# A change to a kernel

A Trainium2 kernel in raw Bass. Each change is traced through the code before it is run; then its result is given, and at the end why.

## The inputs

From the reference program:

~~~python
kernel_name = 'mk_prb_d1_jaxref_r4_77c3dc'
_drawn_inputs = setup_inputs
def setup_inputs(seed: int=0):
    np.random.seed(seed)
    _w = jnp.asarray
    def _L0_attn_setup():
        import jax, jax.numpy as jnp
        import numpy as np
        B, S, DIN, DIM = (1, 1024, 256, 256)
        NH, NKV = (16, 4)
        HD = DIM // NH
        GS = NH // NKV
        key = jax.random.key(seed)
        ks = jax.random.split(key, 5)
        def w(k, shape, fan_in):
            return jax.random.normal(k, shape, jnp.float32) * fan_in ** (-0.5)
        return {'x': jax.random.normal(ks[0], (B, S, DIN), jnp.float32), 'wq': w(ks[1], (DIM, DIN), DIN), 'wk': w(ks[2], (NKV * HD, DIN), DIN), 'wv': w(ks[3], (NKV * HD, DIN), DIN), 'wo': w(ks[4], (DIM, DIM), DIM)}
    _L0_attn_in = _L0_attn_setup()
    def _L0_ffn_setup():
        import jax, jax.numpy as jnp
        import numpy as np
        B, N, D = (4, 1024, 256)
        E, S, F = (16, 64, 512)
        DO = 256
        EPS = 1e-05
        def _layernorm(x, g, b):
            mu = jnp.mean(x, axis=-1, keepdims=True)
            var = jnp.mean(jnp.square(x - mu), axis=-1, keepdims=True)
            return (x - mu) * jax.lax.rsqrt(var + EPS) * g + b
        key = jax.random.key(seed)
        ks = jax.random.split(key, 8)
        d = {'x': jax.random.normal(ks[0], (B, N, D), dtype=jnp.float32), 'norm_g': jnp.ones((D,), jnp.float32), 'norm_b': jnp.zeros((D,), jnp.float32), 'slot_g': jnp.ones((D,), jnp.float32), 'slot_b': jnp.zeros((D,), jnp.float32), 'scale': jnp.ones((1,), jnp.float32), 'slot_embeds': jax.random.normal(ks[1], (E, S, D), jnp.float32) / np.sqrt(D), 'Wg': jax.random.normal(ks[2], (E, D, F), jnp.float32) * np.sqrt(2.0 / (D + F)), 'bg': jnp.zeros((E, F), jnp.float32), 'Wu': jax.random.normal(ks[3], (E, D, F), jnp.float32) * np.sqrt(2.0 / (D + F)), 'bu': jnp.zeros((E, F), jnp.float32), 'Wd': jax.random.normal(ks[4], (E, F, DO), jnp.float32) * np.sqrt(2.0 / (F + DO)), 'bd': jnp.zeros((E, DO), jnp.float32)}
        return d
    _L0_ffn_in = _L0_ffn_setup()
    _d = {'L0_attn_x': _L0_attn_in['x'], 'L0_attn_wq': _L0_attn_in['wq'], 'L0_attn_wk': _L0_attn_in['wk'], 'L0_attn_wv': _L0_attn_in['wv'], 'L0_attn_wo': _L0_attn_in['wo'], 'L0_ffn_norm_g': _L0_ffn_in['norm_g'], 'L0_ffn_norm_b': _L0_ffn_in['norm_b'], 'L0_ffn_slot_g': _L0_ffn_in['slot_g'], 'L0_ffn_slot_b': _L0_ffn_in['slot_b'], 'L0_ffn_scale': _L0_ffn_in['scale'], 'L0_ffn_slot_embeds': _L0_ffn_in['slot_embeds'], 'L0_ffn_Wg': _L0_ffn_in['Wg'], 'L0_ffn_bg': _L0_ffn_in['bg'], 'L0_ffn_Wu': _L0_ffn_in['Wu'], 'L0_ffn_bu': _L0_ffn_in['bu'], 'L0_ffn_Wd': _L0_ffn_in['Wd'], 'L0_ffn_bd': _L0_ffn_in['bd']}
    _x0 = _d['L0_attn_x']
    _d['L0_attn_x'] = jax.random.normal(jax.random.fold_in(jax.random.key(seed), 1), (4, 2048, 256), dtype=_x0.dtype)
    del _x0
    return _d
def setup_inputs(seed=0):
    import zlib
    import numpy as np
    out = dict(_drawn_inputs(seed))
    spreads = {'L0_ffn_norm_g': (1.0, 0.2),
     'L0_ffn_norm_b': (0.0, 0.1),
     'L0_ffn_slot_g': (1.0, 0.2),
     'L0_ffn_slot_b': (0.0, 0.1),
     'L0_ffn_bg': (0.0, 0.1),
     'L0_ffn_bu': (0.0, 0.1),
     'L0_ffn_bd': (0.0, 0.1)}
    factors = {}
    for name, (base, spread) in spreads.items():
        noise = np.random.default_rng([zlib.crc32(name.encode()), seed]).standard_normal(out[name].shape)
        drawn = base * np.exp(spread * noise) if base else spread * noise
        out[name] = jnp.asarray(drawn.astype(out[name].dtype))
    for name, factor in factors.items():
        out[name] = (out[name] * factor).astype(out[name].dtype)
    return out
~~~

## The kernel

This version passes the check below. Parts that the changes do not touch are left out, as marked.

~~~python
from contextlib import ExitStack
import concourse.bass as bass
from concourse import mybir
ALU = mybir.AluOpType
ACT = mybir.ActivationFunctionType
AX = mybir.AxisListType
F32 = mybir.dt.float32
BF16 = mybir.dt.bfloat16
F32R = mybir.dt.float32r
RMAX = bass.bass_isa.ReduceOp.max
P = 128
B, S, D = 4, 2048, 256
NH, NKV, HD = 16, 4, 16
GS = NH // NKV
# ... lines 15 to 20 left out
CH = 512
TPC = CH // P
CPB = S // CH
NCH = TOK // CH
# ... lines 25 to 29 left out
RG = 64
NRG = P // RG
HL = GS // NRG
VW = 32
# ... lines 34 to 42 left out
def wait_apart(eng, sem, value, passed):
    eng.wait_ge(sem, value)
    eng.sem_inc(passed, 1)
def prepare(nc, w, io):
    with ExitStack() as ctx:
# ... lines 48 to 55 left out
        bank = a.ps("bank", [P, 8, 512])
# ... lines 57 to 62 left out
        jobs.append(([(wq[:, m, k * P:(k + 1) * P], P, (k * DK + m) * P) for k in range(DK) for m in range(DK)],
                     w["wqT"][:, :, :].rearrange("p k n -> p (k n)"), P))
        jobs.append(([(wkv[:, k * P:(k + 1) * P], P, k * P) for k in range(DK)],
                     w["wkvT"][:, :, :].rearrange("p k n -> p (k n)"), P))
        jobs.append(([(wo[:, m, k * P:(k + 1) * P], P, (k * DK + m) * P) for k in range(DK) for m in range(DK)],
                     w["woT"][:, :, :].rearrange("p k n -> p (k n)"), P))
        jobs.append(([(bgr[:, f * P:(f + 1) * P], E, f * E) for f in range(F // P)],
                     w["bgT"][:, :, :].rearrange("p f e -> p (f e)"), P))
        jobs.append(([(bur[:, f * P:(f + 1) * P], E, f * E) for f in range(F // P)],
                     w["buT"][:, :, :].rearrange("p f e -> p (f e)"), P))
        jobs.append(([(gb[:, :], 2 * DK, 0)], w["gbT"][:, :], P))
        for k in range(DK):
            for h in range(SB // 4):
                jobs.append(([(se[:, 4 * h + j, k * P:(k + 1) * P], P, j * P) for j in range(4)],
                             w["seTh"][:, k, h * 512:(h + 1) * 512], P))
        with nc.Block() as block:
            @block.sync
            def _(sp):
# ... lines 81 to 92 left out
                for i, v in enumerate(("norm_g", "norm_b")):
# ... lines 94 to 97 left out
            def _(pool):
# ... lines 99 to 106 left out
                tri = w["causal"][:, CH - P:CH]
# ... lines 108 to 114 left out
            def _(dve):
# ... lines 116 to 140 left out
                for i, (parts, dest, _) in enumerate(jobs):
                    dve.wait_ge(turned, i + 1)
                    src = bank[:, i % 8, 0:dest.shape[1]]
                    if i == 0:
                        for k in range(DK):
                            for r in range(NRG):
                                ins = nc.vector.tensor_copy(
                                    w["wqT"][:, k, :].rearrange("p (g d r e) -> p r g e d", g=NKV, d=HD, r=NRG)[:, r],
                                    bank[:, 0, k * D:(k + 1) * D].rearrange("p (g e r d) -> p r g e d", g=NKV, r=NRG,
# ... lines 150 to 160 left out
            def _(pe):
                pe.wait_ge(made, 2)
                pe.wait_ge(loaded, 16 * (NLOAD + 1))
                for i, (parts, dest, _) in enumerate(jobs):
# ... lines 165 to 168 left out
                    for src, rows, col in parts:
                        last = nc.tensor.transpose(bank[:, i % 8, col:col + rows], src, ident[0:rows, 0:rows])
                    last.then_inc(turned, 1)
def project(nc, w, io, scr):
    with ExitStack() as ctx:
        a = Alloc(nc, ctx, "proj")
        passed = a.sem("passed")
# ... lines 176 to 179 left out
        xT = a.sb("xT", [P, 2, DK, CH])
        yT = a.sb("yT", [P, 2, DK, CH])
        part = a.sb("part", [P, 2, 3, 2, CH], F32R)
        vT = a.sb("vT", [64, CH])
        v = a.sb("v", [P, 2, NKV, TPC, VW])
        xTp = a.ps("xTp", [P, DK, CH])
        yTp = a.ps("yTp", [P, DK, CH])
        pj = a.ps("pj", [P, 3, CH])
# ... lines 188 to 203 left out
        rows = lambda s: slice(64, 128) if s == 2 else slice(0, 128)
# ... lines 205 to 213 left out
        with nc.Block() as block:
            @block.sync
            def _(sp):
# ... lines 217 to 220 left out
                def chunk(i, j, q):
                    sp.wait_ge(y_ready, i * TPC + TPC)
                    sp.dma_start(scr["y"][i], y[:, q]).then_inc(out[q], 16)
                    wait_apart(sp, low_ready, 3 * i + 6, passed)
                    for m in range(2):
                        sp.dma_start(scr["q_out"][i, m], part[:, q, m].bitcast(F32)).then_inc(out[q], 16)
                    sp.dma_start(scr["k_out"][i], part[64:128, q, 2].bitcast(F32)).then_inc(out[q], 16)
# ... lines 228 to 237 left out
            def _(dve):
# ... lines 239 to 241 left out
                def stats(r, i, j, q):
# ... lines 243 to 251 left out
                    wait_apart(dve, st_done[r], i * 2 * TPC + TPC, passed)
                    for t in range(TPC):
                        nc.vector.bn_aggr(mv[:, r, q, t, :], st[:, r, t, :]).then_inc(st_done[r], 1)
                def norm(r, i, j, q):
                    src, dst, ready = ((x, xn, xn_ready), (xn, y, y_ready))[r]
# ... lines 257 to 263 left out
                    for t in range(TPC):
                        nc.vector.tensor_scalar(dst[:, q, t], src[:, q, t], mv[:, r, q, t, 0:1],
                                                rs[:, r, q, t:t + 1], ALU.subtract, ALU.mult).then_inc(ready, 1)
                def splits(i, q):
                    for s in range(3):
                        dve.wait_ge(high_ready, 3 * i + s + 1)
                        r = rows(s)
                        nc.vector.tensor_tensor(part[r, q, s, 1, :], pj[r, s, :], part[r, q, s, 0, :].bitcast(F32),
# ... lines 272 to 288 left out
            def _(pool):
                def roots(r, i, q):
                    wait_apart(pool, st_done[r], i * 2 * TPC + 2 * TPC, passed)
# ... lines 292 to 305 left out
            def _(act):
# ... lines 307 to 320 left out
                def step(i, j, q):
# ... lines 322 to 324 left out
                    for s in range(3):
                        r = rows(s)
                        act.wait_ge(pj_ready, 3 * i + s + 1)
                        if s == 2:
                            act.wait_ge(vp_ready, i + 1)
                            nc.scalar.copy(vT[:, :], pj[0:64, 2, :]).then_inc(vT_ready, 1)
                        nc.scalar.copy(part[r, q, s, 0, :], pj[r, s, :]).then_inc(high_ready, 1)
                    if not known(i) or i + 1 <= LAST:
                        x_turned(i + 1, j + q, 1 - q)
                    for k in range(DK):
                        act.wait_ge(yT_ready, DK * (i + 2) + k + 1)
                        nc.scalar.activation(yT[:, q, k, :], yTp[:, k, :], ACT.Identity,
                                             scale=w["gbT"][:, k:k + 1],
                                             bias=w["gbT"][:, DK + k:DK + k + 1]).then_inc(yT_kept, 1)
                x_turned(0, 0, 0)
                steps(step, act)
                values(LAST, LAST % 2)
            @block.tensor
            def _(pe):
                def turn_x(i, q):
                    pe.wait_ge(xn_ready, i * TPC + 3 * TPC)
                    for k in range(DK):
                        pe.wait_ge(xT_kept, DK * i + k + 1)
                        for t in range(TPC):
                            last = nc.tensor.transpose(xTp[:, k, t * P:(t + 1) * P], xn[:, q, t, k * P:(k + 1) * P],
                                                       idn[:])
                        last.then_inc(xT_ready, 1)
                def turn_y(i, q):
                    pe.wait_ge(y_ready, i * TPC + TPC)
                    for k in range(DK):
                        pe.wait_ge(yT_kept, DK * i + k + 1)
                        for t in range(TPC):
                            last = nc.tensor.transpose(yTp[:, k, t * P:(t + 1) * P], y[:, q, t, k * P:(k + 1) * P],
                                                       idn[:])
                        last.then_inc(yT_ready, 1)
                def products(i, q):
                    pe.wait_ge(xT_kept, DK * i + 2 * DK)
                    for s in range(3):
                        pe.wait_ge(low_ready, 3 * i + s + 1)
                        for k in range(DK):
                            lhsT = w["wqT"][:, k, s * P:(s + 1) * P] if s < 2 else w["wkvT"][:, k, :]
                            last = nc.tensor.matmul(pj[:, s, :], lhsT, xT[:, q, k, :], start=(k == 0),
                                                    stop=(k == DK - 1))
                        last.then_inc(pj_ready, 1)
                def turn_v(i):
                    pe.wait_ge(v_ready, i + 1)
                    wait_apart(pe, vT_ready, i + 1, passed)
                    for t in range(TPC):
                        last = nc.tensor.transpose(vp[:, t, 0:64], vT[:, t * P:(t + 1) * P], idn[0:64, 0:64])
                    last.then_inc(vp_ready, 1)
                def step(i, j, q):
                    if not known(i) or i >= 1:
                        turn_v(i - 1)
                    products(i, q)
                    if not known(i) or i + 1 <= LAST:
                        turn_x(i + 1, 1 - q)
                    turn_y(i, q)
                turn_x(0, 0)
                steps(step, pe)
                turn_v(LAST)
def attend(nc, w, scr):
    def chunk_units(c):
        full = [(c, kb) for kb in range(TPC * c)]
        diag = [(c, TPC * c + i) for i in range(TPC)]
        if c == 0:
            return [diag[i] for i in (0, 3, 1, 2)]
        n = len(full) + TPC
        at = [(2 * i + 1) * n // (2 * TPC) for i in range(TPC)]
        rest = iter(full)
        return [diag[at.index(k)] if k in at else next(rest) for k in range(n)]
    UNITS = [u for c in range(CPB) for u in chunk_units(c)]
    NU = len(UNITS)
    NBG = B * NKV
    STEPS = NBG * NU
# ... lines 399 to 407 stand in the diff
        return [next(diag) if k in at else next(full) for k in range(n)]
    MAXES = [x for c in range(CPB) for pair in zip(chunk_maxes(c, 1), chunk_maxes(c, 0)) for x in pair]
    NM = len(MAXES)
# ... lines 411 to 417 stand in the diff
    NPR = 4
    FIRST_LOADS = {0: 1, 16: 2, 56: 3}
    first = [u for u in range(NU) if u == 0 or UNITS[u - 1][0] != UNITS[u][0]]
    final = [u for u in range(NU) if u == NU - 1 or UNITS[u + 1][0] != UNITS[u][0]]
    on_diag = [u for u, (c, kb) in enumerate(UNITS) if kb >= TPC * c]
    last_max = [max(n for n, x in enumerate(MAXES) if x[0] == c) + 1 for c in range(CPB)]
    ALL_STEPS = range(-LEAD, STEPS + C_LAG + 1)
    def unit(n):
        c, kb = UNITS[n % NU]
        return n // NU, c, kb, max(0, kb - TPC * c) * P
    def maxes_of(s):
        lo = MPS * (s + LEAD)
        return [k for k in range(lo, lo + MPS) if k < NBG * NM]
    def m_events(s):
        lo, hi = MPS * (s + LEAD), MPS * (s + LEAD + 1)
        return [(bg, c) for bg in range(NBG) for c in range(CPB) if lo < bg * NM + last_max[c] <= hi]
    def c_events(s, lag):
        n = s - lag
        return [(n // NU, UNITS[n % NU][0])] if 0 <= n < STEPS and n % NU in final else []
    def program(s):
        xs = [("x", k) for k in maxes_of(s)]
        ev = [("m",) + e for e in m_events(s - M_LAG)] + [("c",) + e for e in c_events(s, C_LAG)]
        if not 0 <= s < STEPS:
            st = [None] * GS
        else:
            st = [("s", s, h) for h in range(GS)]
        av = [("a", s - AV_LAG)] if 0 <= s - AV_LAG < STEPS else []
# ... lines 445 to 453 stand in the diff
        passed = a.sem("passed")
        qs = a.sb("qs", [P, NKV, CPB, HL * CH], F32R)
        ks = a.sb("ks", [P, NKV, S], F32R)
        v = a.sb("v", [P, NKV, TPB, VW])
        pr = a.sb("pr", [P, NPR, GS, CH])
        junk = a.sb("junk", [P, 2, CH], BF16)
        mx = a.sb("mx", [P, 2, ROWS, CPB])
        nm = a.sb("nm", [P, ROWS])
        nml = a.sb("nml", [P, NRG, 2, HL * TPC], F32R)
        mrow = a.sb("mrow", [2 * ROWS, CPB, P], F32R)
        cT = a.sb("cT", [P, 2, CH])
        rz = a.sb("rz", [P, TPC, GS])
        cn = a.sb("cn", [P, CPB, TPC, GS * HD])
        ring = a.ps("ring", [P, NBANK, CH])
        acc = a.ps("acc", [P, CH])
        sem = a.sem
        loaded = [sem(f"loaded{g}") for g in range(NKV)]
        zeroed = [sem(f"zeroed{g}") for g in range(NKV)]
        m_rows = [sem(f"m_rows{c}") for c in range(CPB)]
        c_out = [sem(f"c_out{c}") for c in range(CPB)]
        ones_set = [sem(f"ones_set{g}") for g in range(NKV)]
        nm_max = sem("nm_max")
        (sT_ready, exp_done, mask_done, pv_done, mb_ready, mb_used, m_step, nm_ready,
         cT_ready, rz_ready) = (
            sem(n) for n in ("sT_ready", "exp_done", "mask_done", "pv_done", "mb_ready",
# ... lines 479 to 491 stand in the diff
                def load(b, g):
                    for j in range(len(Q_PART)):
                        for rg in range(NRG):
                            r = slice(RG * rg + HD * j, RG * rg + HD * (j + 1))
                            if b == 0 and HD * j >= 32:
                                sp.wait_ge(zeroed[g], 2 * NRG)
                            sp.dma_start(qs[r, g].bitcast(F32), scr["q_in"][b, Q_PART[j], g, rg]).then_inc(loaded[g], 16)
                            sp.dma_start(ks[r, g].bitcast(F32), scr["k_in"][b, K_PART[j], g]).then_inc(loaded[g], 16)
                    sp.dma_start(v[:, g].rearrange("p (c t) w -> p c (t w)", c=CPB),
                                 scr["v_in"][b, :, g]).then_inc(loaded[g], 16)
                def load_first(g):
                    load(0, g)
                    for rg in range(NRG):
                        for hl in range(2):
                            row = RG * rg + KR + hl
                            sp.dma_start(ks[row:row + 1, g, :].bitcast(F32),
                                         w["ones"][0:S // 64, :].bitcast(F32)).then_inc(ones_set[g], 16)
                load_first(0)
                for s in ALL_STEPS:
                    if s in FIRST_LOADS:
                        load_first(FIRST_LOADS[s])
                    for e in program(s):
                        if e[0] == "m":
                            _, bg, c = e
                            sp.wait_ge(mb_used, turn[e] + 1)
                            for rg in range(NRG):
                                row = RG * rg + KR
                                sp.dma_start(qs[row:row + 2, bg % NKV, c, :].bitcast(F32),
                                             mrow[rg * ROWS:(rg + 1) * ROWS, c, :].bitcast(F32)).then_inc(m_rows[c], 16)
                        elif e[0] == "c":
                            _, bg, c = e
                            g = bg % NKV
                            sp.wait_ge(mb_used, turn[e] + 1)
                            sp.dma_start(scr["ctx_out"][bg // NKV, c, :, :, g * GS * HD:(g + 1) * GS * HD],
                                         cn[:, c]).then_inc(c_out[c], 16)
                    bg = (s - AV_LAG) // NU
                    if s >= NU and (s - AV_LAG) % NU == 0 and bg + NKV - 1 < NBG:
                        sp.wait_ge(pv_done, bg * NU)
                        load((bg - 1) // NKV + 1, (bg - 1) % NKV)
                for c in range(CPB):
                    sp.wait_ge(c_out[c], 16 * NBG)
            @block.gpsimd
            def _(pool):
                for g in range(1, NKV):
                    for rg in range(NRG):
                        r = slice(RG * rg + 32, RG * (rg + 1))
                        nc.gpsimd.memset(qs[r, g].bitcast(F32), 0.0).then_inc(zeroed[g], 1)
                        nc.gpsimd.memset(ks[r, g].bitcast(F32), 0.0).then_inc(zeroed[g], 1)
                for g in range(1, NKV):
                    pool.wait_ge(zeroed[g], 2 * NRG)
                for s in ALL_STEPS:
                    if 0 <= s < STEPS and s % NU in on_diag:
                        bg, c, kb, off = unit(s)
                        wait_apart(pool, exp_done, GS * s + GS, passed)
                        blk = pr[:, s % NPR, :, off:off + P]
                        nc.gpsimd.affine_select(out=blk, in_=blk, compare_op=ALU.is_ge, fill=0.0, base=0,
                                                pattern=[[0, GS], [1, P]],
                                                channel_multiplier=-1).then_inc(mask_done, 1)
                    for bg, c in m_events(s):
                        m = bg * CPB + c
                        if m >= 1:
                            pool.wait_ge(mb_ready, turn["m", (m - 1) // CPB, (m - 1) % CPB] + 1)
                        pool.wait_ge(nm_max, m + 1)
                        by_group = nm[:].rearrange("p (r x) -> p r x", r=NRG)
                        nc.gpsimd.tensor_copy(nml[:, :, 0, :], by_group).then_inc(m_step, 1)
                        pool.wait_ge(m_step, m + 1)
                        nc.gpsimd.tensor_tensor(nml[:, :, 1, :], by_group, nml[:, :, 0, :].bitcast(F32),
                                                ALU.subtract).then_inc(nm_ready, 1)
            @block.scalar
            def _(act):
                for s in ALL_STEPS:
                    if 0 <= s < STEPS:
                        bg, c, kb, off = unit(s)
# ... lines 565 to 572 stand in the diff
                        act.wait_ge(pv_done, s - AV_LAG + 1)
                        if m >= 2:
                            act.wait_ge(rz_ready, m - 1)
                        nc.scalar.copy(cT[:, c % 2, :], acc[:, :]).then_inc(cT_ready, 1)
            @block.vector
            def _(dve):
                for rg in range(NRG):
# ... lines 580 to 614 stand in the diff
                            dve.wait_ge(rz_ready, bg * CPB + c + 1)
                            if bg >= 1:
                                dve.wait_ge(c_out[c], 16 * bg)
                            nc.vector.tensor_tensor(cn[:, c].rearrange("p t (h d) -> p t h d", h=GS),
# ... lines 619 to 631 stand in the diff
                    for e in program(s):
                        if e[0] == "s":
                            _, n, h = e
                            bg, c, kb, off = unit(n)
                            g, rg, hf = bg % NKV, h % NRG, h // NRG
                            if h == 0 and n % NU in first:
                                if bg < NKV and c == 0:
                                    pe.wait_ge(ones_set[g], 16 * 2 * NRG)
# ... lines 640 to 646 stand in the diff
                            k = e[1]
                            bg, (c, h, t, j) = k // NM, MAXES[k % NM]
                            g = bg % NKV
                            if k % NM == 0:
                                pe.wait_ge(loaded[g], 16 * NLD * (bg // NKV + 1))
                            wait_bank(pe, e)
# ... lines 653 to 665 stand in the diff
                            _, bg, c = e
# ... lines 667 to 673 stand in the diff
                            n = e[1]
                            bg, c, kb, off = unit(n)
                            pe.wait_ge(exp_done, GS * n + GS)
                            if n % NU in on_diag:
                                pe.wait_ge(mask_done, bg * len(on_diag) + on_diag.index(n % NU) + 1)
                            if n % NU in first and bg + c > 0:
                                pe.wait_ge(cT_ready, bg * CPB + c)
                            for h in range(GS):
                                last = nc.tensor.matmul(acc[VW * h:VW * (h + 1), off:CH], v[:, bg % NKV, kb, :],
                                                        pr[:, n % NPR, h, off:CH], start=(n % NU in first),
                                                        stop=(n % NU in final), skip_group_check=True)
                            last.then_inc(pv_done, 1)
def dispatch(nc, w, scr):
    HB = SB // 2
    with ExitStack() as ctx:
        a = Alloc(nc, ctx, "dis")
        passed = a.sem("passed")
        yT = a.sb("yT", [P, 2, DK, CH])
        yTh, yTl = a.sb("yTh", [P, CPB, DK, CH], F32R), a.sb("yTl", [P, CPB, DK, CH], F32R)
        y = a.sb("y", [P, TPB, D + 2])
        lg = a.sb("lg", [P, TPB, NS])
        e1 = a.sb("e1", [P, 2, NS])
        nr = a.sb("nr", [P, TPB])
        zr = a.sb("zr", [P, TPB])
        cm = a.sb("cm", [P, NS])
        ca = a.sb("ca", [P, NS])
        rz = a.sb("rz", [P, SB])
        sl = a.sb("sl", [P, HB, D])
        slT = a.sb("slT", [P, HB, DK, P])
        lp = a.ps("lp", [P, 4, 512])
        dp = a.ps("dp", [P, 4, 512])
        sem = a.sem
        yT_in = [sem(f"yT_in{c}") for c in range(CPB)]
        y_in = [sem(f"y_in{c}") for c in range(CPB)]
        e_out0, e_out1, z_out, s_out = (sem(n) for n in ("e_out0", "e_out1", "z_out", "s_out"))
        e_out = [e_out0, e_out1]
        (ones_set, lp_ready, lg_ready, nr_ready, cm_done, ca_ready, e1_ready, d_ready, rz_ready, sl_ready, slT_ready, slT_kept) = (
            sem(n) for n in ("ones_set", "lp_ready", "lg_ready", "nr_ready", "cm_done", "ca_ready", "e1_ready",
                             "d_ready", "rz_ready", "sl_ready", "slT_ready",
                             "slT_kept"))
        sub_v, sub_p = sem("sub_v"), sem("sub_p")
        yT_high, yT_split = sem("yT_high"), sem("yT_split")
        d_free = sem("d_free")
        credits = [(slT_kept, DK * SB), (ca_ready, 2), (e_out0, 16), (e_out1, 16),
                   (z_out, 16), (s_out, 16 * 2 * SB), (lg_ready, 2), (sub_p, TPB), (sub_v, TPB), (d_free, 1)]
        bank = lambda s: (lp if s < HB else dp)[:, s % HB, :]
        with nc.Block() as block:
            @block.sync
            def _(sp):
                for s, n in credits:
                    sp.sem_inc(s, n)
                def slots_out(b):
                    for s in range(SB):
                        sp.wait_ge(slT_kept, DK * (b * SB + SB + s + 1))
                        for k in range(DK):
                            sp.dma_start(scr["slot_out"][b, s, k],
                                         slT[:, s % HB, k, :].rearrange("p (e j) -> p e j", e=2)).then_inc(s_out, 16)
                def load_y(b, c, first):
                    if not first:
                        sp.wait_ge(d_free, 2 * TPB * (b - 1) + TPB + TPC * c + TPC + 1)
                    sp.dma_start(y[:, TPC * c:TPC * (c + 1), 0:D], scr["y_in"][b, c]).then_inc(y_in[c], 16)
                def batch(b, first):
                    for c in range(CPB):
                        if not (first and c < 2):
                            sp.wait_ge(yT_split, b * CPB + c - 1)
                        sp.dma_start(yT[:, c % 2], scr["yT_in"][b, c]).then_inc(yT_in[c], 16)
                    for c in range(CPB):
                        load_y(b, c, first)
                    if not first:
                        slots_out(b - 1)
                    for t in range(TPB):
                        sp.wait_ge(e1_ready, b * TPB + t + 1)
                        sp.dma_start(scr["e1"][b, t], e1[:, t % 2]).then_inc(e_out[t % 2], 16)
                    sp.dma_start(scr["zr"][b], zr[:, :]).then_inc(z_out, 16)
                batch(0, True)
# ... lines 749 to 756 left out
            def _(act):
                with act.Fori(0, B) as b:
# ... lines 759 to 777 left out
                    for s in range(SB):
# ... lines 779 to 783 left out
                        for k in range(DK):
                            nc.scalar.activation(slT[:, s % HB, k, :], bank(s)[:, k * P:(k + 1) * P], ACT.Identity,
# ... lines 786 to 788 left out
            def _(dve):
                nc.vector.memset(y[:, :, D:D + 2], 1.0).then_inc(ones_set, 1)
                def less_max(b, hf, t):
                    h = slice(hf * 512, (hf + 1) * 512)
# ... lines 793 to 795 left out
                def slots(b, hf):
                    for s in range(hf * HB, (hf + 1) * HB):
# ... lines 798 to 801 left out
                        nc.vector.reciprocal(rz[:, s:s + 1], bank(s)[:, D:D + 1]).then_inc(rz_ready, 1)
# ... lines 803 to 805 left out
                        nc.vector.tensor_scalar(sl[:, s % HB, :], bank(s)[:, 0:D], rz[:, s:s + 1], None,
                                                ALU.mult).then_inc(sl_ready, 1)
                with dve.Fori(0, B) as b:
                    for t in range(TPB):
# ... lines 810 to 812 left out
                        nc.vector.tensor_reduce(nr[:, t:t + 1], lg[:, t, :], AX.X, ALU.max,
                                                negate=True).then_inc(nr_ready, 1)
# ... lines 815 to 825 left out
            def _(pool):
                with pool.Fori(0, B) as b:
                    pool.wait_ge(lg_ready, b * TPB + 2)
                    for c in range(CPB):
                        wait_apart(pool, yT_in[c], 16 * b + 16, passed)
                        nc.gpsimd.tensor_copy(yTh[:, c], yT[:, c % 2]).then_inc(yT_high, 1)
                        pool.wait_ge(yT_high, b * CPB + c + 1)
# ... lines 833 to 835 left out
                    for hf in range(2):
                        h = slice(hf * 512, (hf + 1) * 512)
                        pool.wait_ge(sub_p, (b + 1) * TPB + hf * (TPB // 2))
                        wait_apart(pool, cm_done, b * TPB + TPB, passed)
# ... lines 840 to 846 left out
            def _(pe):
                pe.wait_ge(ones_set, 1)
                with pe.Fori(0, B) as b:
                    pe.wait_ge(slT_kept, DK * (b * SB + HB))
                    for t in range(TPB):
                        if t % TPC == 0:
                            pe.wait_ge(yT_split, b * CPB + t // TPC + 1)
                        pe.wait_ge(lg_ready, b * TPB + t + 1)
                        for h in range(2):
                            for k in range(DK):
                                for lhs, rhs in ((yTh, "seTh"), (yTh, "seTl"), (yTl, "seTh")):
                                    last = nc.tensor.matmul(lp[:, 2 * (t % 2) + h, :],
                                                            lhs[:, t // TPC, k, (t % TPC) * P:(t % TPC + 1) * P],
                                                            w[rhs][:, k, h * 512:(h + 1) * 512],
                                                            start=(k == 0 and lhs is yTh and rhs == "seTh"),
                                                            stop=(k == DK - 1 and lhs is yTl))
                        last.then_inc(lp_ready, 1)
                    pe.wait_ge(lg_ready, b * TPB + TPB + 2)
                    pe.wait_ge(slT_kept, DK * (b * SB + SB))
                    for c in range(CPB):
                        pe.wait_ge(y_in[c], 16 * b + 16)
                    def turn(hf):
                        for s in range(hf * HB, (hf + 1) * HB):
                            pe.wait_ge(sl_ready, b * SB + s + 1)
                            for k in range(DK):
                                last = nc.tensor.transpose(bank(s)[:, k * P:(k + 1) * P], sl[:, s % HB, k * P:(k + 1) * P],
                                                           w["ident"][:])
                            last.then_inc(slT_ready, 1)
                    for hf in range(2):
                        for t in range(TPB):
                            if hf and t == 5:
                                turn(0)
                            pe.wait_ge(d_ready, (2 * b + hf) * TPB + t + 1)
                            for s in range(HB):
                                last = nc.tensor.matmul(bank(hf * HB + s)[:, 0:D + 1],
                                                        lg[:, t, (hf * HB + s) * P:(hf * HB + s + 1) * P],
                                                        y[:, t, 0:D + 1], start=(t == 0), stop=(t == TPB - 1))
                            last.then_inc(d_free, 1)
                    turn(1)
def experts(nc, w, io, scr):
    FB = F // P
    RB = B * SL // P
    NB = 4
    NGU, NDN = 3, 2
    with ExitStack() as ctx:
        a = Alloc(nc, ctx, "exp")
        wg, wu = a.sb("wg", [P, NB, DK, F]), a.sb("wu", [P, NB, DK, F])
        wd = a.sb("wd", [P, NB, FB, D])
# ... lines 895 to 908 left out
        with nc.Block() as block:
            @block.sync
            def _(sp):
                def load_gu(e):
# ... lines 913 to 915 left out
                    for dst, src in ((sl[:, q], scr["slot_in"][e]), (wg[:, q], io["Wg"][e]), (wu[:, q], io["Wu"][e])):
                        sp.dma_start(dst, src).then_inc(gu_in[q], 16)
                def load_down(e):
# ... lines 919 to 922 left out
                    for dst, src in ((wd[:, q], io["Wd"][e]), (bd[:, q], io["bd"][e].partition_broadcast(P))):
                        sp.dma_start(dst, src).then_inc(down_in[q], 16)
                def store(e):
                    sp.wait_ge(eo_ready, RB * (e + 1))
                    for b in range(B):
                        r = slice(SL * (b % 2), SL * (b % 2) + SL)
# ... lines 929 to 973 left out
            def _(pe):
                def gate_up(e):
                    q = e % NB
                    pe.wait_ge(gu_in[q], 16 * NGU * (e // NB + 1))
                    for half in range(FB // 2):
                        if e >= 1:
                            pe.wait_ge(h_ready, FB * (e - 1) + 2 * half + 2)
                        for f in (2 * half, 2 * half + 1):
                            for dst, wt in ((gp, wg), (up, wu)):
                                for k in range(DK):
                                    last = nc.tensor.matmul(dst[:, f, :], wt[:, q, k, f * P:(f + 1) * P], sl[:, q, k, :],
                                                            start=(k == 0), stop=(k == DK - 1))
                        last.then_inc(gu_ready, 1)
                def down(e):
# ... lines 988 to 991 left out
                    for r in range(RB):
                        for f in range(FB):
                            last = nc.tensor.matmul(op[:, e % 2, r, :], h[:, e % 2, f, r * P:(r + 1) * P],
                                                    wd[:, e % NB, f, :], start=(f == 0), stop=(f == FB - 1))
                    last.then_inc(o_ready, 1)
# ... lines 997 to 1001 left out
def combine(nc, w, io, scr):
    NB = 4
    with ExitStack() as ctx:
# ... lines 1005 to 1014 left out
        part = a.sb("part", [P, 2, D])
# ... lines 1016 to 1030 left out
        with nc.Block() as block:
# ... lines 1032 to 1071 left out
            def _(dve):
                with dve.Fori(0, B) as b:
                    for t in range(TPB + 1):
# ... lines 1075 to 1094 left out
                        if t > 0:
# ... lines 1096 to 1099 left out
                            nc.vector.scalar_tensor_tensor(out=part[:, q, :], in0=mp[:, q, 0:D],
# ... lines 1101 to 1104 left out
                            nc.vector.tensor_tensor(o[:, q, :], part[:, q, :], mp[:, q, D:2 * D],
# ... lines 1106 to 1118 left out
            def _(pe):
                pe.wait_ge(wo_split, 1)
                with pe.Fori(0, B) as b:
                    for t in range(TPB + 1):
                        if t < TPB:
# ... lines 1124 to 1131 left out
                            for k in range(DK):
                                last = nc.tensor.transpose(tp[:, q, 2, k * P:(k + 1) * P], c[:, t % NB, k * P:(k + 1) * P],
                                                           w["ident"][:])
                            last.then_inc(turned, 1)
                        if t > 0:
# ... lines 1137 to 1142 left out
                            for k in range(DK):
                                for lhs, rhs in ((ch, woh), (ch, wol), (cl, woh)):
                                    nc.tensor.matmul(mp[:, q, D:2 * D], lhs[:, q, k, :], rhs[:, k, :],
                                                     start=(k == 0 and rhs is woh and lhs is ch),
                                                     stop=(k == DK - 1 and lhs is cl))
                            pe.wait_ge(e1l_kept, n + 3)
                            for s in range(SB):
                                for lhs, rhs in ((e1h, eoh), (e1h, eol), (e1l, eoh)):
                                    last = nc.tensor.matmul(mp[:, q, 0:D], lhs[:, q, s, :], rhs[:, b, s, :],
                                                            start=(s == 0 and rhs is eoh and lhs is e1h),
                                                            stop=(s == SB - 1 and lhs is e1l))
                            last.then_inc(m_ready, 1)
def block_kernel(nc, x, wq, wk, wv, wo, norm_g, norm_b, slot_g, slot_b, scale, slot_embeds,
                 Wg, bg, Wu, bu, Wd, bd, out):
    def dram(name, shape, dt=F32):
        return nc.dram_tensor(name, shape, dt, kind="Internal").ap()
    q_d = dram("q_parts", [2, NCH, D, CH])
# ... lines 1160 to 1162 left out
    yT_d = dram("y_cols", [NCH, P, DK, CH])
# ... lines 1164 to 1177 left out
    scr = {
        "q_out": q_d.rearrange("a i (m p) t -> i m p a t", p=P),
        "q_in": q_d.rearrange("a (b c) (g d r e) t -> b a g r d c (e t)", g=NKV, d=HD, r=NRG, b=B),
        "k_out": k_d.rearrange("a p (i t) -> i p a t", t=CH),
# ... lines 1182 to 1194 left out
    with ExitStack() as ctx:
        a = Alloc(nc, ctx, "w")
        w = {
            "ident": a.sb("ident", [P, P]), "causal": a.sb("causal", [P, CH]),
# ... lines 1199 to 1213 left out
def kernel(**inputs):
# ... lines 1215 to 1220 left out
    for name in _INS:
        a = _np.ascontiguousarray(inputs[name])
        arrays[f"in_{name}_dram"] = a
        args.append(nc.dram_tensor(f"in_{name}_dram", a.shape, _mybir.dt.from_np(a.dtype), kind="ExternalInput").ap())
    for i, (shape, dtype) in enumerate(_OUTS):
        dt = _mybir.dt.from_np(_np.dtype(dtype))
        args.append(nc.dram_tensor(f"out_{i}_dram", shape, dt, kind="ExternalOutput").ap())
# ... lines 1228 to 1231 left out
~~~

## The check

Each version is built for the chip and then run in the instruction-level simulator with its race detector on. The run must end, and the outputs must be finite and agree with the reference within bounds. A version can fail by a data race, a semaphore race, a deadlock, NaN or inf, wrong values, a read of memory that it has not written, or a refusal by the build. The simulator fills memory that was never written with NaN and refuses most reads of bytes that still belong to an earlier tile.

## Change 1, to the kernel above

~~~diff
--- before.py
+++ after.py
@@ -399,9 +399,7 @@
     def chunk_maxes(c, rg):
         heads = [h for h in range(GS) if h % NRG == rg]
         full = [(c, h, t, j) for t in range(TPC) for h in heads for j in range(c)]
-        diag = [(c, h, t, c) for t in (3, 0, 2, 1) for h in heads]
-        if rg == 0:
-            diag = diag[len(diag) // 2:] + diag[:len(diag) // 2]
+        diag = [(c, h, t, c) for h in heads for t in (1, 3, 2, 0)]
         n = len(full) + len(diag)
         at = {(2 * i + 1) * n // (2 * len(diag)) for i in range(len(diag))}
         full, diag = iter(full), iter(diag)
@@ -411,7 +409,7 @@
     MPS = NM // NU
     NBANK = 7
     LEAD = 22
-    M_LAG = 2
+    M_LAG = 3
     AV_LAG = 2
     C_LAG = 4
     ROWS = GS * TPC
@@ -445,9 +443,34 @@
         xs = xs + [None] * (MPS - len(xs))
         out = [st[0], xs[0], st[1], xs[1]] + ev + [xs[2], st[2], st[3], xs[3]] + av
         return [e for e in out if e]
+    def width(e):
+        if e[0] == "s":
+            return CH - unit(e[1])[3]
+        if e[0] == "x":
+            c, h, t, j = MAXES[e[1] % NM]
+            return CH if j < c else (t + 1) * P
+        return P if e[0] == "m" else CH
+    def place(fills):
+        held = [[] for _ in range(NBANK)]
+        where, before, mates, part, taken = {}, {}, {}, [], 0
+        for n, e in enumerate(fills):
+            need = width(e)
+            half = e[0], {"s": lambda: (e[1], e[2] % NRG), "x": lambda: MAXES[e[1] % NM][1] % NRG}.get(e[0], lambda: n)()
+            part = [p for p in part if n - p[2] <= NEAR]
+            spot = next((p for p in part if p[3] == half and CH - p[1] >= need), None)
+            if spot is None:
+                spot = [taken % NBANK, 0, n, half]
+                part = [p for p in part if p[0] != spot[0]] + [spot]
+                taken += 1
+                before[e], held[spot[0]] = held[spot[0]], []
+            where[e] = spot[0], spot[1]
+            held[spot[0]].append(e)
+            mates[e] = held[spot[0]]
+            spot[1] += need
+        return where, before, {e: m[-1] for e, m in mates.items()}
+    NEAR = 4
     fills = [e for s in ALL_STEPS for e in program(s) if e[0] != "a"]
-    bank_of = {e: n % NBANK for n, e in enumerate(fills)}
-    before = {e: fills[n - NBANK] for n, e in enumerate(fills) if n >= NBANK}
+    where, before, last_mate = place(fills)
     turn = {e: n for n, e in enumerate(e for e in fills if e[0] != "s")}
     with ExitStack() as ctx:
         a = Alloc(nc, ctx, "att")
@@ -479,13 +502,15 @@
                              "mb_used", "m_step", "nm_ready", "cT_ready", "rz_ready"))
         NLD = NRG * (len(Q_PART) + len(K_PART)) + 1
         def wait_bank(pe, e):
-            if e in before:
-                kind = before[e][0]
-                if kind == "s":
-                    _, n, h = before[e]
-                    pe.wait_ge(exp_done, GS * n + h + 1)
-                else:
-                    pe.wait_ge(mb_used, turn[before[e]] + 1)
+            exps = [GS * x[1] + x[2] + 1 for x in before.get(e, ()) if x[0] == "s"]
+            rest = [turn[x] + 1 for x in before.get(e, ()) if x[0] != "s"]
+            if exps:
+                pe.wait_ge(exp_done, max(exps))
+            if rest:
+                pe.wait_ge(mb_used, max(rest))
+        def spot(e, rows=slice(0, P)):
+            bank, col = where[e]
+            return ring[rows, bank, col:col + width(e)]
         with nc.Block() as block:
             @block.sync
             def _(sp):
@@ -565,8 +590,8 @@
                         if s >= NPR:
                             act.wait_ge(pv_done, s - NPR + 1)
                         for h in range(GS):
-                            act.wait_ge(sT_ready, GS * s + h + 1)
-                            nc.scalar.activation(pr[:, s % NPR, h, off:CH], ring[:, bank_of["s", s, h], off:CH],
+                            act.wait_ge(sT_ready, GS * s + last_mate["s", s, h][2] + 1)
+                            nc.scalar.activation(pr[:, s % NPR, h, off:CH], spot(("s", s, h)),
                                                  ACT.Exp, scale=float(HD) ** -0.5).then_inc(exp_done, 1)
                     for bg, c in c_events(s, AV_LAG):
                         m = bg * CPB + c
@@ -580,35 +605,47 @@
                     r = slice(RG * rg + 32, RG * (rg + 1))
                     nc.vector.memset(qs[r, 0].bitcast(F32), 0.0).then_inc(zeroed[0], 1)
                     nc.vector.memset(ks[r, 0].bitcast(F32), 0.0).then_inc(zeroed[0], 1)
+                def row_maxes(s):
+                    for bg, c in m_events(s):
+                        m = bg * CPB + c
+                        dve.wait_ge(mb_used, turn["x", maxes_of(s)[-1]] + 1)
+                        if m >= 1:
+                            dve.wait_ge(nm_ready, m)
+                        nc.vector.tensor_reduce(nm[:], mx[:, c % 2, :, 0:c + 1], AX.X, ALU.max,
+                                                negate=True).then_inc(nm_max, 1)
                 for s in ALL_STEPS:
+                    if not maxes_of(s):
+                        row_maxes(s - 1)
                     for e in program(s):
                         if e[0] in ("s", "a"):
                             continue
-                        n, bank = turn[e], bank_of[e]
+                        n = turn[e]
                         if e[0] == "x":
                             c, h, t, j = MAXES[e[1] % NM]
                             r = (h % NRG * HL + h // NRG) * TPC + t
                             dst = mx[:, c % 2, r, j:j + 1]
                             if j < c:
-                                dve.wait_ge(mb_ready, n + 1)
-                                nc.vector.tensor_reduce(dst, ring[:, bank, :], AX.X, ALU.max).then_inc(mb_used, 1)
+                                dve.wait_ge(mb_ready, turn[last_mate[e]] + 1)
+                                nc.vector.tensor_reduce(dst, spot(e), AX.X, ALU.max).then_inc(mb_used, 1)
                             else:
                                 wd = (t + 1) * P
                                 if n >= 2:
                                     dve.wait_ge(mb_used, n - 1)
-                                wait_apart(dve, mb_ready, n + 1, passed)
-                                nc.vector.tensor_tensor_reduce(junk[:, h % 2, 0:wd], ring[:, bank, 0:wd],
+                                wait_apart(dve, mb_ready, turn[last_mate[e]] + 1, passed)
+                                nc.vector.tensor_tensor_reduce(junk[:, h % 2, 0:wd], spot(e),
                                                                w["causal"][:, CH - wd:CH], 1.0, LOW, ALU.add, ALU.max,
                                                                dst).then_inc(mb_used, 1)
+                            if e[1] == maxes_of(s)[0]:
+                                row_maxes(s - 1)
                         elif e[0] == "m":
                             _, bg, c = e
                             dve.wait_ge(mb_ready, n + 1)
                             if bg >= 1:
                                 dve.wait_ge(m_rows[c], 16 * NRG * bg)
-                            nc.vector.tensor_copy(mrow[:, c, :], ring[0:2 * ROWS, bank, 0:P]).then_inc(mb_used, 1)
+                            nc.vector.tensor_copy(mrow[:, c, :], spot(e, slice(0, 2 * ROWS))).then_inc(mb_used, 1)
                         else:
                             _, bg, c = e
-                            ct = ring[:, bank, :].rearrange("p (t h w) -> p t h w", t=TPC, h=GS)
+                            ct = spot(e).rearrange("p (t h w) -> p t h w", t=TPC, h=GS)
                             dve.wait_ge(mb_ready, n + 1)
                             dve.wait_ge(mb_used, n)
                             nc.vector.reciprocal(rz[:, :, :], ct[:, :, :, HD]).then_inc(rz_ready, 1)
@@ -619,13 +656,6 @@
                                                     ct[:, :, :, 0:HD],
                                                     rz[:, :, :].unsqueeze(3).to_broadcast([P, TPC, GS, HD]),
                                                     ALU.mult).then_inc(mb_used, 1)
-                    for bg, c in m_events(s):
-                        m = bg * CPB + c
-                        dve.wait_ge(mb_used, turn["x", maxes_of(s)[-1]] + 1)
-                        if m >= 1:
-                            dve.wait_ge(nm_ready, m)
-                        nc.vector.tensor_reduce(nm[:], mx[:, c % 2, :, 0:c + 1], AX.X, ALU.max,
-                                                negate=True).then_inc(nm_max, 1)
             @block.tensor
             def _(pe):
                 for s in ALL_STEPS:
@@ -640,7 +670,7 @@
                                 pe.wait_ge(m_rows[c], 16 * NRG * (bg + 1))
                             wait_bank(pe, e)
                             r = slice(RG * rg, RG * (rg + 1))
-                            nc.tensor.matmul(ring[:, bank_of[e], off:CH], ks[r, g, kb * P:(kb + 1) * P],
+                            nc.tensor.matmul(spot(e), ks[r, g, kb * P:(kb + 1) * P],
                                              qs[r, g, c, hf * CH + off:(hf + 1) * CH],
                                              start=True, stop=True).then_inc(sT_ready, 1)
                         elif e[0] == "x":
@@ -653,13 +683,13 @@
                             r = slice(RG * (h % NRG), RG * (h % NRG) + KR)
                             q0 = h // NRG * CH + t * P
                             wd = CH if j < c else (t + 1) * P
-                            nc.tensor.matmul(ring[:, bank_of[e], 0:wd], qs[r, g, c, q0:q0 + P],
+                            nc.tensor.matmul(spot(e), qs[r, g, c, q0:q0 + P],
                                              ks[r, g, j * CH:j * CH + wd], start=True, stop=True).then_inc(mb_ready, 1)
                         elif e[0] == "m":
                             _, bg, c = e
                             wait_bank(pe, e)
                             pe.wait_ge(nm_ready, bg * CPB + c + 1)
-                            nc.tensor.transpose(ring[0:2 * ROWS, bank_of[e], 0:P],
+                            nc.tensor.transpose(spot(e, slice(0, 2 * ROWS)),
                                                 nml[:].rearrange("p r a x -> p (r a x)").bitcast(F32),
                                                 w["ident"][:]).then_inc(mb_ready, 1)
                         elif e[0] == "c":
@@ -667,7 +697,7 @@
                             wait_bank(pe, e)
                             pe.wait_ge(cT_ready, bg * CPB + c + 1)
                             for t in range(TPC):
-                                last = nc.tensor.transpose(ring[:, bank_of[e], t * P:(t + 1) * P],
+                                last = nc.tensor.transpose(spot(e)[:, t * P:(t + 1) * P],
                                                            cT[:, c % 2, t * P:(t + 1) * P], w["ident"][:])
                             last.then_inc(mb_ready, 1)
                         else:
~~~

### Trace

1. The hunks in order.
   - `chunk_maxes`: the diagonal entries run head by head with t in (1, 3, 2, 0). This touches `MAXES`.
   - `M_LAG` goes from 2 to 3: the place of "m" events.
   - `width`/`place`/`where`/`before`/`last_mate` replace `bank_of`. Several fills may share one `ring` bank.
   - `wait_bank` takes lists; `spot(e)` gives the bank and column slice.
   - ACT's exp waits `sT_ready` for the last mate and reads `spot`.
   - DVE: `row_maxes` replaces the block at the end of each step, and runs after the first x of the next step. Reads go through `spot` with waits on `turn[last_mate[e]] + 1`.
   - PE: the s, x, m and c destinations become `spot`.

2. Counts. Per chunk c each row group has 8c full entries and 8 diagonal ones, so a chunk has 16(c+1). `last_max` = 16, 48, 96, 160, NM = 160. NU = 4+8+12+16 = 40, so MPS = 4. Each (h, t) pair still appears once on the diagonal, and each list has the same length, so `zip` drops nothing. Chunk ends fall on multiples of 4, which are step boundaries. The maxima are order-independent, so values are untouched.

3. Placing by hand. A full step emits s0, x0, s1, x1, ev, x2, s2, s3, x3. `zip(chunk_maxes(c, 1), chunk_maxes(c, 0))` makes x0, x2 row group 1 and x1, x3 row group 0. Without events, x0 to x2 is 3 fills apart, x1 to x3 is 4, x3 to the next x1 is 4; s1 to s3 is 4, s0 to s2 is 5. With `NEAR = 4`, s1 and s3 pair when each is at most 256 wide, while s0 and s2 pair only where there are no x fills between. Diagonal widths per head are 256, 512, 384, 128; 384 + 128 = 512 fits exactly. `CH - p[1] >= need` keeps every slice inside its 512-column bank.

4. Can two row tiles write one bank at once? The Trainium skill's PSUM page says different row tiles of one tiling mode writing one bank and quadrant at once collide. `half` contains the kind plus `e[2] % NRG` for s and `MAXES[...][1] % NRG` for x, and the lhs rows are `RG * rg` or `RG * (h % NRG)`. Mates therefore share the row group. "m" and "c" carry `n`, which is unique, so nothing joins them.

5. Can PE write a bank while its first slice is being read? ACT waits `GS * s + last_mate["s", s, h][2] + 1`; s mates share n, so the step is right. DVE waits `turn[last_mate[e]] + 1` on `mb_ready`. Both counters are raised by matmuls, which complete in program order by the TensorE page. `mates[e] = held[spot[0]]` is the shared list and is read after all joins, so `[-1]` is the true last. A bank holds one kind, so only one reader engine touches it. This closes the collision question for the present occupants.

6. Is the reopened bank free? Only an opener gets `before[e]`, the whole old list; `held` is then a new list. `wait_bank` waits on the maximum of `exp_done` or `mb_used` over it, and every reader increments in queue order. A joiner has no entry, but PE has already passed the opener's wait, which covered the whole bank. Stale `part` entries are removed by `p[0] != spot[0]`.

7. Does `start=True` of a mate damage the first slice? Every s and x matmul is a single `start=True, stop=True`. By the PSUM page `first_mm` clears bits, not data, and no group is open across mates. The first slice stays readable.

8. Can waiting for a later mate deadlock? A mate is at most 4 fills after the opener. A fill in between reopens a bank at least 7 openings old, whose last mate was issued at most 4 fills after its own opening, hence earlier.
   - "a" in between: a(s-2) needs exps of step s-2, whose mates lie in that step, and `mask_done` of s-2. Pool must pass `m_events(s-3)` first, which needs `row_maxes(s-3)`, after x0 of step s-2. The last possible mate of that x0 is 4 fills later. In a full step it is x2 of the same step; without s fills it reaches x0 of s-1. Both precede PE's a(s-2) in step s.
   - "c" in between: PE at n+4 waits `cT_ready`, made by ACT in step n+2. Already issued.
   - x crossing a group boundary: the first x of group bg waits `loaded[g]` at step 40·bg-22. Its load is issued near 40(bg-3)+2, or steps 0, 16, 56 against uses at 18, 58, 98. The SP waits before those points refer to older turns, so no cycle.

9. The delayed row maxima. s = -22 calls `row_maxes(-23)`: `lo` = -4, `hi` = 0, no event. Group 0's events fall at s = -19, -11, 1, 17; group 1's first at 21. `row_maxes(17)` runs after x0 of step 18, pool forms `nml`, PE's "m" comes in step 20; chunk 3's first s is step 24. Chunk 2: "m" at 4, use at 12. Chunk 0: "m" at -16, use at 0. Last x step is 617; at 618 `maxes_of` is empty, so `if not maxes_of(s): row_maxes(s - 1)` fires for the event at 617, and PE's "m" is at 620, inside the range ending at 644. Each event runs exactly once.

10. Is `mx` overwritten or read early? `row_maxes` waits `mb_used` for the last x of its own step, so RAW on DVE has a semaphore. The x0 issued before it belongs to the next chunk: parities 0,1,0,1 then 0, always the other half. The same half is next written at least 15 x operations later, and `dve.wait_ge(mb_used, n - 1)` before diagonal entries in between covers the read by then. `nm` is protected by `dve.wait_ge(nm_ready, m)`; `nml` by pool's wait for the preceding "m" transpose. Closest events are 4 steps apart (17 and 21), and PE's transpose at 20 precedes, so that wait is met.

11. Is `junk[:, h % 2]` safe in the new order? h % 2 equals the row group, and x entries still alternate 1, 0. Same-slot writes are two or more turns apart; `dve.wait_ge(mb_used, n - 1)` covers all turns through n-2. Closed, head-major order included.

12. Operand shapes. The exp output `off:CH` has width CH-off, equal to `width`. The masked reduction has (t+1)·128 on `junk`, `spot` and `causal`. "m" gives 32 rows × 128, from 32 columns of `nml`. "c" gets the full 512, then slices of 128. Column starts are multiples of 128 fp32 elements. PSUM stays 7 + 1 banks; no SBUF tile grows.

13. Semaphore use. `held` contains one kind, so `wait_bank` emits at most one wait. `mb_ready`, `sT_ready`, `mb_used` and `exp_done` each keep one incrementing engine, and all waits are lower bounds on monotonic counts. DVE walks non-s events in the order that `turn` counts.

14. Weighing. No fault was found. The riskiest new access is DVE or ACT reading one slice of a bank that PE is still filling with a mate. The lines `dve.wait_ge(mb_ready, turn[last_mate[e]] + 1)` and `act.wait_ge(sT_ready, GS * s + last_mate["s", s, h][2] + 1)` close it, with `half` keeping row tiles apart. Second is a wait cycle through the late `row_maxes`, answered by `M_LAG = 3` and the 4-fill window. The forecast is a pass.

Verdict before the run: it passes the check (chance of passing: 90 in 100).

### Result

The version passed the check.

## Why change 1 passed

A near version failed with a data race:

~~~text
PsumBankConflict: PSUM bank conflict (core 0): PE WRITE(att_ring) and the earlier PE WRITE(att_ring) both use PSUM bank 0, partitions 0-31, and nothing orders them: the earlier instruction is PE instruction #452 and engine PE is only synchronized with PE instructions through #451. PSUM collision: two Tensor Engine matmuls from different row tiles (stationary operands at SBUF partitions 64 and 0, tiling mode 64x128) write the same PSUM bank quadrant (partitions 0-127 and 0-127) without ordering. The PE array runs different row tiles of one tiling mode concurrently; on trn2 this is NRT error 1004 (PSUM_COLLISION) at 4 or more fp32 columns per matmul and silently wrong sums at 1-2 columns.
[cut]
~~~

From that version to this one (the hunks that bear on the fault; 5 others are left out):

~~~diff
--- before.py
+++ after.py
@@ -452,23 +452,24 @@
         return P if e[0] == "m" else CH
     def place(fills):
-        held = [[None] * (CH // P) for _ in range(NBANK)]
-        where, before, part, taken = {}, {}, [], 0
+        held = [[] for _ in range(NBANK)]
+        where, before, mates, part, taken = {}, {}, {}, [], 0
         for n, e in enumerate(fills):
-            need = width(e) // P
+            need = width(e)
+            half = e[0], {"s": lambda: (e[1], e[2] % NRG), "x": lambda: MAXES[e[1] % NM][1] % NRG}.get(e[0], lambda: n)()
             part = [p for p in part if n - p[2] <= NEAR]
-            spot = next((p for p in part if CH // P - p[1] >= need), None)
+            spot = next((p for p in part if p[3] == half and CH - p[1] >= need), None)
             if spot is None:
-                spot = [taken % NBANK, 0, n]
+                spot = [taken % NBANK, 0, n, half]
                 part = [p for p in part if p[0] != spot[0]] + [spot]
                 taken += 1
-            bank, q, _ = spot
-            where[e] = bank, q * P
-            before[e] = {x for x in held[bank][q:q + need] if x}
-            held[bank][q:q + need] = [e] * need
+                before[e], held[spot[0]] = held[spot[0]], []
+            where[e] = spot[0], spot[1]
+            held[spot[0]].append(e)
+            mates[e] = held[spot[0]]
             spot[1] += need
-        return where, before
+        return where, before, {e: m[-1] for e, m in mates.items()}
     NEAR = 4
     fills = [e for s in ALL_STEPS for e in program(s) if e[0] != "a"]
-    where, before = place(fills)
+    where, before, last_mate = place(fills)
     turn = {e: n for n, e in enumerate(e for e in fills if e[0] != "s")}
     with ExitStack() as ctx:
~~~

The change puts several narrow scores or maxima in one `ring` bank, so two PE writes, or a PE write and a reader, could meet there. The message gives the rule, and the Trainium skill's PSUM page agrees: matmuls from different row tiles of one tiling mode may not write one bank quadrant unordered. Queue order on PE does not separate them.

In this version `half` carries `e[2] % NRG` for scores and `MAXES[...][1] % NRG` for maxima, and a fill joins only where `p[3] == half`. Mates therefore read the same stationary partitions. A reopened bank waits for its whole former list through `before[e], held[spot[0]] = held[spot[0]], []`. Readers wait for the last mate, so PE is not still filling the bank they read.

The near version joined on free width alone, `if CH // P - p[1] >= need`, and its `before[e]` listed only former holders of the same columns. Its run reports two PE writes to bank 0 with stationary operands at partitions 64 and 0, PE being synchronized only through #451. The message does not name the fills. Likely they were mates of opposite row groups; a reopened bank with unawaited old columns is the other possibility. The new `place` excludes both. The old kernel gave every fill a whole bank and waited for the reader of the fill `NBANK` earlier.

The trace in hindsight. The forecast was right. Step 4 decided it: `half` keeps the row groups apart, which is what the near run violates. Steps 5 and 6 close the reader and reopening cases. Recounted: `last_max` 16, 48, 96, 160; events at -19, -11, 1, 17 and 21; the final x step 617 with its "m" at 620; x distances 3 and 4. The pass settles the doubts of steps 8 and 9 about a wait cycle in the simulator; it settles nothing about the chip. No step rested on left-out lines.

To carry over. When small matmul outputs are packed into a shared PSUM bank, check that writers of one tiling mode in one quadrant of the bank use the same row tile or are ordered by a wait or an explicit drain, that readers wait for the last writer, and that reuse waits for every former occupant of the bank, not only those in the same columns.
